# A change to a kernel

A Trainium2 kernel in raw Bass. Each change is traced through the code before it is run; then its result is given, and at the end why.

## The inputs

From the reference program:

~~~python
kernel_name = 'mk_conv_preact_d4_conv_nchw48_r2_64373b'
~~~

The reference program's inputs, by name, type and shape:

~~~text
x: float32 [4, 48, 128, 128]
L0_conv_qkv_w: float32 [144, 48, 1, 1]
L0_conv_dw_w: float32 [144, 1, 3, 3]
L0_conv_proj_w: float32 [48, 48, 1, 1]
L0_conv_temperature: float32 [1, 1, 1]
L1_conv_down_w: float32 [48, 48, 5]
L1_conv_down_b: float32 [48]
L1_conv_right_w: float32 [48, 48, 5]
L1_conv_right_b: float32 [48]
L1_conv_left_w: float32 [48, 48, 5]
L1_conv_left_b: float32 [48]
L2_conv_down_w: float32 [48, 48, 5]
L2_conv_down_b: float32 [48]
L2_conv_right_w: float32 [48, 48, 5]
L2_conv_right_b: float32 [48]
L2_conv_left_w: float32 [48, 48, 5]
L2_conv_left_b: float32 [48]
L3_conv_W1: float32 [48, 16]
L3_conv_b1: float32 [16]
L3_conv_gamma: float32 [8]
L3_conv_beta: float32 [8]
L3_conv_dw_w: float32 [8, 1, 3, 3]
L3_conv_dw_b: float32 [8]
L3_conv_pw_w: float32 [8, 8, 1, 1]
L3_conv_pw_b: float32 [8]
L3_conv_W2: float32 [8, 48]
L3_conv_b2: float32 [48]
~~~

## The kernel

This version passes the check below. Parts that the changes do not touch are left out, as marked.

~~~python
from contextlib import ExitStack
import concourse.bass as bass
from concourse import mybir
ALU = mybir.AluOpType
ACT = mybir.ActivationFunctionType
AX = mybir.AxisListType.X
F32 = mybir.dt.float32
ds = bass.ds
NB, C, H, W = 4, 48, 128, 128
HALF = 64
P = HALF + C
LO, HI = slice(0, C), slice(HALF, P)
K2, J2 = H // 2, W // 2
SUB = K2 * J2
IMG = 2 * SUB
COLS = NB * IMG
BN = 512
NSTAT = IMG // BN
GN_EPS = 1e-5
NORM_FLOOR_SQ = 1e-24
IN_ROWS = 16
IN_COLS = IN_ROWS * W
LOADS = H // IN_ROWS
BLK = 8
NBLK = K2 // BLK
ZSUB = (BLK + 2) * J2
PAIRS = 4 * NBLK
QK = 2 * C
STEPS = H - 1
PASSES = 4
CHUNK = 2048
NCH = COLS // CHUNK
PER = IMG // CHUNK
VCH = 2
V_COLS = 5120
TOK = 48
HID = 16
G = HID // 2
TCOLS = H * W * C // 128
TPAIRS = TCOLS // (2 * TOK)
GROUPS = TPAIRS // 4
GW = W + 2
WQ = 16
NQ = W // WQ
LN_EPS = 1e-5
TWO = 2
X_STATS = 1 + NB * LOADS
SLOTS = (0, 2, 5, 8, 11, 14)
N_CONST = 11
N_GATE = 6 + 2 * G
N_SCAN_DMA = 2 + 6 * 10
N_BAND = G * 3 * 5
ATT_LINKS = 8
MLP_LINKS = 10
EARLY = 10
class Chain:
    def __init__(self, eng, sem):
        self.eng, self.sem, self.links, self.turn = eng, sem, 0, None
    def enter(self, turn, rate):
        self.turn, self.rate, self.first = turn, rate, self.links
    def leave(self, turns):
        assert self.links == self.first + self.rate, (self.links - self.first, self.rate)
        self.links, self.turn = self.first + turns * self.rate, None
    def link(self, ins):
        ins.then_inc(self.sem, 1)
        self.links += 1
        self.eng.wait_ge(self.sem, self.links if self.turn is None else self.turn * self.rate + self.links)
def build(nc, x, qkv_t, v_w, dw_t, dw_v, proj_t, temp, scan_w, scan_b,
          w1, b1, gamma, beta, gdw, gdw_b, gpw_t, gpw_b, w2, b2,
          ident_c, group_half_c, group_flat_c, saved, flat, out):
    with ExitStack() as ctx:
        def sb(name, shape):
            return ctx.enter_context(nc.sbuf_tensor(name, shape, F32))
        def sem(name):
            return ctx.enter_context(nc.semaphore(name))
        image = sb("image", [128, COLS])
        identp = sb("identp", [128, 130])
        group_half = sb("group_half", [P, P])
# ... lines 79 to 92 left out
        work = sb("work", [128, 13300])
        ident = identp[:, 1:129]
        image5 = image[0:P, :].rearrange("p (b s k j) -> p b s k j", b=NB, s=2, k=K2)
        def cut(at, dims, parts=128):
            n = 1
            for m in dims:
                n *= m
            v = work[0:parts, at:at + n]
            if len(dims) == 2:
                v = v.rearrange("p (a b) -> p a b", a=dims[0])
            elif len(dims) == 3:
                v = v.rearrange("p (a b c) -> p a b c", a=dims[0], b=dims[1])
            return v
        rows_in = [band[0:P, :, :].rearrange("p a b -> p (a b)")[:, 0:IN_COLS], cut(13300 - IN_COLS, [IN_COLS], P)]
        blk_z = [cut(i * 2 * ZSUB, [2 * ZSUB], P) for i in range(2)]
        blk_n = [cut((2 + i) * 2 * ZSUB, [2 * ZSUB], P) for i in range(2)]
        at = 8 * ZSUB
        qkv_sb = cut(at, [3 * C], P)
        at += 3 * C
        qk_w = [cut(at + i * 6 * QK, [3, 2, QK], P) for i in range(2)]
        at += 12 * QK
        v_taps = cut(at, [9, P], C)
        at += 9 * P
        out_w = [cut(at + i * 3 * P, [3, P], P) for i in range(2)]
        at += 6 * P
        dw_sb = cut(at, [9, 3 * C], P)
        at += 27 * C
        gram = cut(at, [QK], QK)
        gram_d = cut(at + QK, [QK], QK)
        at += 2 * QK
        v_sb, proj_sb, logits, probs, probs_n, mix_t = (cut(at + i * C, [C], C) for i in range(6))
        ones = cut(at + 6 * C, [C], QK)
        at += 7 * C
        dwv_sb, temp_sb, col = cut(at, [9], C), cut(at + 9, [1], C), cut(at + 10, [8], QK)
# ... lines 127 to 132 left out
        back = [cut(i * CHUNK, [CHUNK], P) for i in range(PER)]
# ... lines 134 to 139 left out
        at = 1024
# ... lines 141 to 160 left out
        bank = [ctx.enter_context(nc.psum_tensor(f"bank{i}", [128, 512], F32)) for i in range(8)]
# ... lines 162 to 166 left out
        s_back_gap = sem("s_back_gap")
# ... lines 168 to 171 left out
        s_zero = sem("s_zero")
        s_border = sem("s_border")
        s_load = [sem(f"s_load{i}") for i in range(2)]
        s_split = sem("s_split")
        s_stat = sem("s_stat")
        s_dve = sem("s_dve")
        s_gn_v = sem("s_gn_v")
        s_gn_mm = sem("s_gn_mm")
        s_gn_std = sem("s_gn_std")
        s_gn = sem("s_gn")
        s_wts = sem("s_wts")
        s_stage = sem("s_stage")
        s_qk = sem("s_qk")
        s_qk_sb = sem("s_qk_sb")
        s_gram = sem("s_gram")
        s_sm_v = sem("s_sm_v")
        s_sm_a = sem("s_sm_a")
        s_sm_t = sem("s_sm_t")
        s_outw = sem("s_outw")
        s_conv = sem("s_conv")
        s_x1 = sem("s_x1")
        s_save = [sem(f"s_save{b}") for b in range(NB)]
        s_scan_w = sem("s_scan_w")
        s_scan_c = sem("s_scan_c")
        s_prod = [sem(f"s_prod{g}") for g in range(2)]
        s_state = [sem(f"s_state{g}") for g in range(2)]
# ... lines 198 to 228 left out
        def own_wait(eng, semaphore, value):
            value = eng.compute_val(value)
            eng.wait_ge(s_gap, 2)
            eng.wait_ge(semaphore, value)
        SCANS = [(True, False, 0, False), (False, False, 0, True), (True, True, 1, False), (False, True, 2, False)]
        def line(g, along_w, at):
            b = slice(2 * g, 2 * g + 2)
            return image5[:, b, at % 2, :, at // 2] if along_w else image5[:, b, at % 2, at // 2, :]
        def step_at(forward, n):
            return (n, n + 1) if forward else (STEPS - n, STEPS - 1 - n)
        def natural(eng, bp, q, m, a, half):
            src, lanes = (LO, HI)[half], (LO, HI)[a]
            o = nat[m % 2][lanes, :].rearrange("p (k s j q) -> p s k j q", k=BLK, s=2, j=J2)
            i0 = image5[src, ds(2 * bp + a, 1), :, ds(q * PER * BLK + m * BLK, BLK), :]
            i1 = back[m][src, a * 2 * BN:(a + 1) * 2 * BN]
            return eng.tensor_tensor(o[:, :, :, :, half], i0.rearrange("p b s k j -> p (b s) k j"),
                                     i1.rearrange("p (s k j) -> p s k j", s=2, k=BLK), ALU.add)
        def hidden_views(i):
            return (hid[:, i * 512:(i + 1) * 512].rearrange("p (g t c) -> p t g c", g=4, t=4),
                    bank[2 + i][:, :].rearrange("p (t g c) -> p t g c", t=4, g=4))
        TAPS = [(LO, 0, 0, 1), (LO, 1, 0, 0), (HI, 0, 0, 2), (HI, 1, 0, 1), (LO, 1, 1, 2), (HI, 0, 1, 0)]
        def conv_rows(sub):
            return [(0, 1, -1), (1, 0, 0), (2, 1, 0)] if sub == 0 else [(0, 0, 0), (1, 1, 0), (2, 0, 1)]
        @block.sync
        def _(sp):
            rows = x.rearrange("b c h w -> b c (h w)")
            sp.wait_ge(s_gap, 2)
            with sp.Fori(0, NB) as b:
                with sp.Fori(0, LOADS // 2) as q:
                    for m in range(2):
                        sp.wait_ge(s_split, b * LOADS + q * 2 + m + 1)
                        src = rows[ds(b, 1), :, ds(q * 2 * IN_COLS + m * IN_COLS, IN_COLS)]
                        sp.dma_start(rows_in[m][LO, :], src.rearrange("b c n -> (b c) n")).then_inc(s_load[m], 16)
                        src = rows[ds(b, 1), :, ds(q * 2 * IN_COLS + m * IN_COLS + 1, IN_COLS - 1)]
                        sp.dma_start(rows_in[m][HI, 0:IN_COLS - 1],
# ... lines 264 to 292 left out
            for i in range(2):
                sp.wait_ge(s_x1, TWO + (NB - 1) * 2 * NBLK + (i + 1) * NBLK)
                for half, rows in enumerate((LO, HI)):
                    dst, src = (v.rearrange("p (s n) -> p s n", s=2)[:, :, i * SUB // 2:(i + 1) * SUB // 2]
                                for v in (saved[0][half, :, (NB - 1) * IMG:], image[rows, (NB - 1) * IMG:]))
                    sp.dma_start(dst, src).then_inc(s_save[NB - 1], 16)
            for b in range(NB):
                sp.wait_ge(s_save[b], 64 if b == NB - 1 else 32)
            sp.wait_ge(s_back_gap, PER)
            def bring(c):
                for half, rows in enumerate((LO, HI)):
                    sp.dma_start(back[c % PER][rows, :],
                                 saved[0][half, :, c * CHUNK:(c + 1) * CHUNK]).then_inc(s_back[c % PER], 16)
            def save_columns(b, c0, c1):
                for half, rows in enumerate((LO, HI)):
                    sp.dma_start(saved[1][half, :, b * IMG + c0:b * IMG + c1],
                                 image[rows, b * IMG + c0:b * IMG + c1]).then_inc(s_save[b], 16)
            for c in range(PER):
                bring(c)
# ... lines 312 to 323 left out
            for b in range(NB):
                sp.wait_ge(s_save[b], 128 if b == NB - 1 else 64)
            with sp.Fori(0, NB // 2) as bp:
                with sp.Fori(0, NBLK // PER) as q:
                    for m in range(PER):
                        sp.wait_ge(s_res, bp * NBLK + PER * q + (m + 1))
                        sp.wait_ge(s_res_p, bp * NBLK + PER * q + (m + 1))
                        for half, rows in enumerate((LO, HI)):
                            kept_rows = saved[1][half].rearrange("p (b s n) -> p b s n", b=NB, s=2)
                            src = kept_rows[:, ds(2 * bp, 2), :, ds(q * PER * BN + m * BN, BN)]
                            sp.dma_start(back[m][rows, :].rearrange("p (a n) -> p a n", a=4),
                                         src.rearrange("p b s n -> p (b s) n")).then_inc(s_back[m], 16)
            for b in range(NB):
                for m in range(2):
# ... lines 338 to 343 left out
            def residual(b):
                sp.wait_ge(s_xn, b + 1)
                sp.dma_start(toks[:, b, :].rearrange("p (c w) -> p c w", c=C), grid[b]).then_inc(s_res3[b % 2], 16)
            residual(0)
            residual(1)
            for b in range(NB):
                if b + 2 < NB:
                    sp.wait_ge(s_b2, b + 1)
                    residual(b + 2)
                sp.wait_ge(s_add, TWO + (b + 1) * 2 * NQ)
                sp.dma_start(grid_out[b], toks[:, b, :].rearrange("p (c w) -> p c w", c=C)).then_inc(s_out, 16)
            sp.wait_ge(s_out, 16 * NB)
        @block.gpsimd
        def _(pool):
            pool_chain = Chain(pool, s_pool)
            def ms(v, value):
                pool_chain.link(nc.gpsimd.memset(v, value))
            for s, n in ((s_split, TWO), (s_qk_sb, TWO), (s_gram, TWO), (s_x1, TWO), (s_res, PER), (s_res_p, PER),
                         (s_conv, 2 * NBLK), (s_qk, 4), (s_swap, 1), (s_add, TWO), (s_flat[0], 32), (s_flat[1], 32)):
                pool.sem_inc(s, n)
            for m in range(2):
                nc.gpsimd.memset(rows_in[m][32:HALF, :], 0.0).then_inc(s_gap, 1)
            pool.wait_ge(s_gap, 2)
            for m in range(2):
                ms(blk_n[m], 0.0)
                nc.gpsimd.memset(blk_z[m], 0.0).then_inc(s_border, 1)
                pool.wait_ge(s_border, m + 1)
            ms(ones, 1.0)
            ms(zero_row, 0.0)
            ms(qk_w[0], 0.0)
            ms(qk_w[1], 0.0)
            ms(v_taps, 0.0)
            ms(out_w[0], 0.0)
            nc.gpsimd.memset(out_w[1], 0.0).then_inc(s_zero, 1)
            pool.wait_ge(s_zero, 1)
            ms(scan_bias[:, :], 0.0)
            nc.gpsimd.memset(scan_wt[:, :, :, :], 0.0).then_inc(s_scan_w, 1)
            pool.wait_ge(s_scan_w, 1)
            pool.wait_ge(s_split, TWO + NB * LOADS)
            pool.wait_ge(s_const, 16 * N_CONST)
            pool.wait_ge(s_gate_w, 16 * N_GATE)
            n = 0
            for c in range(G):
                for dx in range(3):
                    for dy in range(3):
                        tap = gdw_sb[:, c * 9 + dy * 3 + dx:c * 9 + dy * 3 + dx + 1]
                        if dy:
                            pool.wait_ge(s_band, n)
                            ins = nc.gpsimd.tensor_scalar(band_tmp[dy - 1], identp[:, dy:dy + 128], tap, None, ALU.mult)
                            ins.then_inc(s_band, 1)
                            pool.wait_ge(s_band, n + 1)
                            nc.gpsimd.tensor_tensor(band[:, c * 3 + dx, :], band[:, c * 3 + dx, :], band_tmp[dy - 1],
                                                    ALU.add).then_inc(s_band, 1)
                            n += 2
                        else:
                            nc.gpsimd.tensor_scalar(band[:, c * 3 + dx, :], identp[:, 0:128], tap, None,
                                                    ALU.mult).then_inc(s_band, 1)
                            n += 1
            assert n == N_BAND
            for g in range(2):
                pool.wait_ge(s_state[g], 1)
            pool.wait_ge(s_band, N_BAND)
            for m in range(PER):
                nc.gpsimd.memset(back[m][32:HALF, :], 0.0).then_inc(s_back_gap, 1)
            pool.wait_ge(s_back_gap, PER)
            pool.wait_ge(s_swap, 6 * K2 + 1)
            for g in range(2):
                pool.wait_ge(s_state[g], PASSES * STEPS + 1)
            with pool.Fori(0, NB) as b:
                for m in range(VCH, PER):
                    pool.wait_ge(s_back[m], b * 32 + 32)
                    dst = image[0:P, ds(b * IMG + m * CHUNK, CHUNK)]
                    nc.gpsimd.tensor_tensor(dst, dst, back[m], ALU.add).then_inc(s_kept_p, 1)
            pool.wait_ge(s_swap, 2 * 6 * K2 + 1)
            for g in range(2):
                pool.wait_ge(s_state[g], 2 * (PASSES * STEPS + 1))
            with pool.Fori(0, NB // 2) as bp:
                with pool.Fori(0, NBLK // PER) as q:
                    for m in range(PER):
                        pool.wait_ge(s_back[m], bp * (NBLK * 8) + q * 32 + (32 * NB + 32))
                        pool.wait_ge(s_flat[m % 2], bp * (NBLK * 16) + q * 64 + (m // 2 * 32 + 32))
                        natural(nc.gpsimd, bp, q, m, 1, 1).then_inc(s_res_p, 1)
            pool.wait_ge(s_flat[0], 32 + 32 * NCH // 2)
            pool.wait_ge(s_flat[1], 32 + 32 * NCH // 2)
            ms(w1_sb, 0.0)
            ms(n_pad, 0.0)
            for m in range(2):
                nc.gpsimd.memset(x_t[m][96:128, :], 1.0).then_inc(s_gate_zero, 1)
            pool.wait_ge(s_gate_zero, 2)
            pool.dma_start(w1_sb[0:TOK, 0:HID], w1).then_inc(s_gate_const, 16)
# ... lines 434 to 436 left out
            pool.wait_ge(s_band, N_BAND)
            nc.gpsimd.tensor_copy(s1[:, 0:WQ], ident[:, 0:WQ]).then_inc(s_band, 1)
            n = N_BAND + 1
            for c in range(1, G):
# ... lines 441 to 457 left out
        def _(act):
# ... lines 459 to 464 left out
            for dst, src in consts:
                act.dma_start(dst, src).then_inc(s_const, 16)
            def split(c):
                m, b, k0 = c % 2, c // LOADS, c % LOADS * BLK
                act.wait_ge(s_load[m], 32 * (c // 2 + 1))
                src = rows_in[m].rearrange("p (k s j q) -> p s k j q", k=BLK, s=2, j=J2)[:, :, :, :, 0]
                nc.scalar.copy(image5[:, b, :, k0:k0 + BLK, :], src).then_inc(s_split, 1)
            for c in range(LOADS):
                split(c)
            def deviation(r, c0=0, c1=NB):
                act.wait_ge(s_gn_v, 3 * r + 3)
                nc.scalar.activation(gn_std[:, c0:c1], gn_var[:, c0:c1], ACT.Sqrt).then_inc(s_gn_std, 1)
            deviation(0, 0, 1)
            def stage(b, n, m):
                for sub in range(2):
                    kk0, rows = 1 - sub, BLK + 1
                    top = isinstance(n, int) and n == 0 and sub == 1
                    bottom = isinstance(n, int) and n == NBLK - 1 and sub == 0
                    if top or bottom:
                        o = sub * ZSUB + (0 if top else BLK + 1) * J2
                        nc.scalar.copy(blk_z[m][:, o:o + J2], zero_row)
                        nc.scalar.copy(blk_n[m][:, o:o + J2], zero_row)
                        rows = BLK
                        kk0 += top
                    for buf, part, d, e in ((blk_z, slice(0, P), (0, J2), (0, J2)),
                                            (blk_n, LO, (0, J2 - 1), (1, J2)), (blk_n, HI, (1, J2), (0, J2 - 1))):
                        dst = buf[m][part, sub * ZSUB + kk0 * J2:sub * ZSUB + (kk0 + rows) * J2]
                        src = image5[part, ds(b, 1), sub, ds(n * BLK - 1 + kk0, rows), e[0]:e[1]]
                        last = nc.scalar.activation(dst.rearrange("p (k j) -> p k j", j=J2)[:, :, d[0]:d[1]],
                                                    src.rearrange("p b k j -> p (b k) j"), ACT.Identity,
                                                    bias=gn_shift[part, ds(b, 1)], scale=gn_scale[part, ds(b, 1)])
                last.then_inc(s_stage, 1)
            def norms(b):
                act.wait_ge(s_sm_v, 5 * b + 1)
                nc.scalar.activation(col[:, 2:3], col[:, 1:2], ACT.Sqrt).then_inc(s_sm_a, 1)
            def exponentials(b):
                act.wait_ge(s_sm_v, 5 * b + 3)
                nc.scalar.activation(probs, logits, ACT.Exp, bias=col[0:C, 5:6],
                                     accum_out=col[0:C, 6:7]).then_inc(s_sm_a, 1)
# ... lines 504 to 513 left out
            with act.Fori(0, NB - 1) as b:
                for n in range(2):
                    own_wait(act, s_conv, b * 2 * NBLK + (2 * NBLK - 2 + 2 * n))
                    own_wait(act, s_qk, b * PAIRS + (PAIRS + 4 * n))
                    stage(b + 1, n, n)
                norms(b)
                own_wait(act, s_qk, b * PAIRS + (PAIRS + 8))
                stage(b + 1, 2, 0)
                exponentials(b)
                own_wait(act, s_qk, b * PAIRS + (PAIRS + 12))
                stage(b + 1, 3, 1)
                with act.Fori(2, NBLK // 2 - 1) as h:
                    for u in range(2):
                        own_wait(act, s_qk, b * PAIRS + 8 * h + (PAIRS + 4 * u))
                        stage(b + 1, 2 * h + u, u)
                for n in range(NBLK - 2, NBLK):
                    own_wait(act, s_qk, b * PAIRS + (PAIRS + 4 * n))
                    stage(b + 1, n, n % 2)
                for n in range(2):
                    own_wait(act, s_qk, b * PAIRS + (2 * PAIRS + 4 * n))
                    stage(b, n, n)
                with act.Fori(1, NBLK // 2 - 1) as h:
                    for u in range(2):
                        own_wait(act, s_conv, b * 2 * NBLK + 4 * h + (2 * NBLK + 2 * u - 2))
                        stage(b, 2 * h + u, u)
                for n in range(NBLK - 2, NBLK):
                    own_wait(act, s_conv, b * 2 * NBLK + (2 * NBLK + 2 * n - 2))
                    stage(b, n, n % 2)
            def normalise(layer, b, c0, c1):
                act.wait_ge(s_gn, 2 * layer + 3 + b // 2)
                act.wait_ge(s_save[b], (layer + 1) * (64 if b == NB - 1 else 32))
                v = image[0:P, b * IMG + c0:b * IMG + c1]
                return nc.scalar.activation(v, v, ACT.Identity, bias=gn_shift[0:P, b:b + 1],
                                            scale=gn_scale[0:P, b:b + 1])
            norms(NB - 1)
            exponentials(NB - 1)
            for n in range(NBLK):
                act.wait_ge(s_conv, (NB - 1 if n < 2 else NB) * 2 * NBLK + 2 * n - 2)
                stage(NB - 1, n, n % 2)
                if n == 1:
                    deviation(2, 0, 2)
                elif n < 6 and n:
                    last = normalise(0, n // 2 - 1, n % 2 * SUB, (n % 2 + 1) * SUB)
            last.then_inc(s_state[0], 1)
            def exchange(along_w, i, n):
                def part(rows, s):
                    v = image5[rows, :, s, :, ds(i, 1)] if along_w else image5[rows, :, s, ds(i, 1), :]
                    return v.rearrange("p b k j -> p b (k j)")
                own_wait(act, s_swap, n + 1)
                nc.scalar.copy(swap_tmp[HI], part(LO, 1)).then_inc(s_swap, 1)
                own_wait(act, s_swap, n + 2)
                nc.scalar.copy(part(LO, 1), part(HI, 0)).then_inc(s_swap, 1)
                own_wait(act, s_swap, n + 3)
                nc.scalar.copy(part(HI, 0), swap_tmp[HI]).then_inc(s_swap, 1)
            for layer in range(2):
                if layer:
                    deviation(2 * layer + 2, 0, 2)
                    for b in range(2):
                        last = normalise(layer, b, 0, IMG)
                    last.then_inc(s_state[0], 1)
                deviation(2 * layer + 3, 2, NB)
                normalise(layer, NB - 1, V_COLS, IMG).then_inc(s_tail, 1)
# ... lines 576 to 583 left out
                for g in range(2):
                    act.wait_ge(s_state[g], layer * (PASSES * STEPS + 1) + 1 + 2 * STEPS)
                exchange(False, 0, n0 + 3 * (K2 - 2))
                exchange(False, K2 - 1, n0 + 3 * (K2 - 1))
# ... lines 588 to 593 left out
                for g in range(2):
                    act.wait_ge(s_state[g], (layer + 1) * (PASSES * STEPS + 1))
                exchange(True, 0, n0 + 3 * (K2 - 1))
            rows = flat.rearrange("b (c n) -> b c n", c=C)
            with act.Fori(0, NB // 2) as bp:
                with act.Fori(0, NBLK // PER) as q:
                    for m in range(PER):
                        act.wait_ge(s_res, bp * NBLK + PER * q + (PER + m + 1))
                        act.wait_ge(s_res_p, bp * NBLK + PER * q + (PER + m + 1))
                        for i, part in enumerate((LO, HI)):
                            dst = rows[ds(2 * bp + i, 1), :, ds(q * PER * CHUNK + m * CHUNK, CHUNK)]
                            act.dma_start(dst.rearrange("b c n -> (b c) n"), nat[m % 2][part, :]).then_inc(s_flat[m % 2], 16)
            deviation(6)
            def take_tokens(b, g):
                act.wait_ge(s_xt_p, b * GROUPS + (g + 1))
                nc.scalar.copy(x_t[0][0:96, :], bank[0][0:96, :]).then_inc(s_xt_a, 1)
            def gelu_twice(b):
                for i in range(4):
                    act.wait_ge(s_hid, b * GROUPS + 4 * (i + 1))
                    nc.scalar.activation(hid_t[:, i * 512:(i + 1) * 512], bank[2 + i][:, :], ACT.Gelu).then_inc(s_gelu, 1)
                act.wait_ge(s_gelu, b * 5 + 4)
                nc.scalar.activation(hid_t, hid_t, ACT.Gelu).then_inc(s_gelu, 1)
            def take_turned(b, first, dst):
                for i in range(2):
                    act.wait_ge(s_gt_p, b * 8 + (first + i))
                    nc.scalar.copy(dst[:, i * 512:(i + 1) * 512], bank[i][:, :]).then_inc(s_gt_a, 1)
            def mlp(b, more):
                for i in range(2):
# ... lines 622 to 644 left out
            mlp(NB - 1, False)
        @block.tensor
        def _(pe):
            mm = nc.tensor.matmul
            def group_sums(r, parts, groups, c0=0, c1=NB):
                pe.wait_ge(s_gn_v, 3 * r + 1)
                mm(bank_gn[0:parts, c0:c1], groups, mean_var[0:parts, c0:c1, 0], start=True, stop=True).then_inc(s_gn_mm, 1)
                pe.wait_ge(s_gn_v, 3 * r + 2)
                mm(bank_gn[0:parts, NB + c0:NB + c1], groups, gn_sq[0:parts, c0:c1], start=True, stop=True).then_inc(s_gn_mm, 1)
            pe.wait_ge(s_const, 16 * N_CONST)
            group_sums(0, P, group_half[:, :], 0, 1)
            pe.wait_ge(s_wts, 1)
            def query_keys(stages, pairs, slots, gram_free):
                def conv_pair(i):
                    n, sub, kp = i // 4, (i // 2) % 2, 2 * (i % 2)
                    if i % 4 == 0:
                        pe.wait_ge(s_stage, stages + (n + 1))
                    pe.wait_ge(s_qk_sb, pairs + (i + 1))
                    for c in range(2):
                        dst = bank[i % 2][:, c * 2 * QK:(c + 1) * 2 * QK]
                        prods = [(buf, dy, s, dk) for buf in range(2) for dy, s, dk in conv_rows(sub)]
                        for t, (buf, dy, s, dk) in enumerate(prods):
                            o = s * ZSUB + (1 + 2 * (kp + c) + dk) * J2
                            last = mm(dst, (blk_z, blk_n)[buf][n % 2][:, o:o + 2 * J2],
                                      qk_w[buf][:, dy].rearrange("p a b -> p (a b)"),
                                      start=(t == 0), stop=(t == len(prods) - 1))
                    last.then_inc(s_qk, 1)
                def gram_pair(i):
                    pe.wait_ge(s_qk_sb, pairs + (i + 1 + TWO))
                    if i == 0:
                        gram_free()
                    for c in range(4):
                        v = qk_sb[i % 2][:, c * QK:(c + 1) * QK]
                        last = mm(bank_gram[0:QK, 0:QK], v, v, start=(i == 0 and c == 0),
                                  stop=(i == PAIRS - 1 and c == 3))
                    last.then_inc(s_gram, 1)
                for i in range(PAIRS + 1):
                    if i < PAIRS:
                        conv_pair(i)
                    if i:
                        gram_pair(i - 1)
                    if i in slots:
                        slots[i]()
            def key_norms(b):
                own_wait(pe, s_sm_v, 5 * b + 2)
                mm(bank_small[0:C, 0:C], ones, gram_d[:, C:QK], start=True, stop=True).then_inc(s_sm_t, 1)
            def mixing(b):
                own_wait(pe, s_sm_v, 5 * b + 4)
                mm(bank_small[0:C, 64:64 + C], probs_n, proj_sb, start=True, stop=True).then_inc(s_sm_t, 1)
            def tap_weights(b):
                pe.wait_ge(s_sm_v, 5 * b + 5)
                for t in range(9):
                    last = mm(bank_wt[0:P, t * C:(t + 1) * C], v_taps[:, t, :], mix_t, start=True, stop=True)
                last.then_inc(s_sm_t, 1)
            def output_conv(b, stages, behind_first=None):
                pe.wait_ge(s_outw, b + 1)
                for n in range(NBLK):
                    pe.wait_ge(s_stage, stages + (n + 1))
                    for sub in range(2):
                        pe.wait_ge(s_x1, b * 2 * NBLK + (2 * n + sub + 1))
                        prods = [(buf, dy, s, dk) for buf in range(2) for dy, s, dk in conv_rows(sub)]
                        for t, (buf, dy, s, dk) in enumerate(prods):
                            o = s * ZSUB + (1 + dk) * J2
                            last = mm(bank_out[sub][0:P, :], out_w[buf][:, dy, :],
                                      (blk_z, blk_n)[buf][n % 2][:, o:o + BLK * J2],
                                      start=(t == 0), stop=(t == len(prods) - 1))
                        last.then_inc(s_conv, 1)
                    if n == 0 and behind_first:
                        behind_first()
            query_keys(0, 0, {PAIRS - 2: lambda: group_sums(1, P, group_half[:, :], 1, NB)}, lambda: None)
            with pe.Fori(0, NB - 1) as b:
                query_keys(b * 2 * NBLK + NBLK, b * PAIRS + PAIRS,
                           {SLOTS[2] - 1: lambda: key_norms(b), SLOTS[4] - 1: lambda: mixing(b),
                            SLOTS[5] - 1: lambda: tap_weights(b)},
                           lambda: pe.wait_ge(s_sm_v, 5 * b + 1))
                output_conv(b, b * 2 * NBLK + 2 * NBLK)
            key_norms(NB - 1)
            mixing(NB - 1)
            tap_weights(NB - 1)
            output_conv(NB - 1, (2 * NB - 1) * NBLK, lambda: group_sums(2, P, group_half[:, :], 0, 2))
            def step(layer, done, scan, n):
                forward, along_w, kind, _ = SCANS[scan]
                at, _ = step_at(forward, n)
                wt = scan_wt[:, 3 * layer + kind]
                for g in range(2):
                    pe.wait_ge(s_state[g], done + (layer * (PASSES * STEPS + 1) + 1))
                    src = line(g, along_w, at)
                    dst = bank[g][0:P, 0:2 * J2].rearrange("p (b j) -> p b j", b=2)
                    mm(dst, wt[:, 1], src, start=True, stop=False)
                    mm(dst[:, :, 1:J2], wt[:, 0], src[:, :, 0:J2 - 1], start=False, stop=False)
                    mm(dst[:, :, 0:J2 - 1], wt[:, 2], src[:, :, 1:J2], start=False, stop=True).then_inc(s_prod[g], 1)
            for layer in range(2):
                if layer:
# ... lines 738 to 750 left out
                def turn_tokens(g):
                    if g >= 2:
                        pe.wait_ge((s_xt_a, s_xt_v)[g % 2], b * (GROUPS // 2) + g // 2)
                    for t in range(4):
                        o = (4 * g + t) * 2 * TOK
                        last = nc.tensor.transpose(bank[g % 2][0:2 * TOK, t * 128:(t + 1) * 128],
                                                   xn[:, o:o + 2 * TOK], ident)
                    last.then_inc(s_xt_p, 1)
                def hidden(g):
                    pe.wait_ge((s_xt_a, s_xt_v)[g % 2], b * (GROUPS // 2) + (g // 2 + 1))
                    if after and g % 8 == 0:
                        pe.wait_ge((s_hid_a, s_hid_v)[g // 8], b * 2)
                    lanes = slice(g % 4 * 2 * HID, (g % 4 + 1) * 2 * HID)
                    last = mm(bank[2 + g // 4][lanes, :], w1_sb, x_t[g % 2][0:97, :], start=True, stop=True)
                    last.then_inc(s_hid, 1)
# ... lines 766 to 770 left out
            def mlp(b, more):
# ... lines 772 to 781 left out
                for q in range(NQ):
                    last = nc.tensor.transpose(bank[q // 4][:, q % 4 * 128:(q % 4 + 1) * 128],
                                               spm[:, q * 128:(q + 1) * 128], ident)
                    if q % 4 == 3:
                        last.then_inc(s_gt_p, 1)
                pe.wait_ge(s_add, b * 2 * NQ + TWO)
                pe.wait_ge(s_ln_a, b * 2 + 2)
                for c in range(G):
# ... lines 790 to 825 left out
        def _(dve):
# ... lines 827 to 829 left out
            stat6 = stats[:, :].rearrange("p (b n) -> p b n", b=NB)
            def take_stats(parts, b, c, src):
                dst = stat6[0:parts, ds(b, 1), ds(c * 6, 6)].rearrange("p b n -> p (b n)")
                return v.bn_stats(dst, src)
            def group_norm(r, parts, n_stat, c0=0, c1=NB):
                p, c = slice(0, parts), slice(c0, c1)
                for b in range(c0, c1):
                    last = v.bn_aggr(mean_var[p, b, :], stat6[p, b, 0:6 * n_stat])
                last.then_inc(s_gn_v, 1)
                dve.wait_ge(s_gn_mm, 2 * r + 1)
                link(v.tensor_copy(gn_mean[p, c], bank_gn[p, c]))
                link(v.tensor_tensor(gn_off[p, c], mean_var[p, c, 0], gn_mean[p, c], ALU.subtract))
                link(v.tensor_tensor(gn_sq[p, c], gn_off[p, c], gn_off[p, c], ALU.mult))
                v.tensor_tensor(gn_sq[p, c], gn_sq[p, c], mean_var[p, c, 1], ALU.add).then_inc(s_gn_v, 1)
                dve.wait_ge(s_gn_mm, 2 * r + 2)
                v.tensor_scalar(gn_var[p, c], bank_gn[p, NB + c0:NB + c1], GN_EPS, None, ALU.add).then_inc(s_gn_v, 1)
                dve.wait_ge(s_gn_std, r + 1)
                link(v.reciprocal(gn_scale[p, c], gn_std[p, c]))
                v.scalar_tensor_tensor(out=gn_shift[p, c], in0=gn_mean[p, c], scalar=-1.0, in1=gn_scale[p, c],
                                       op0=ALU.mult, op1=ALU.mult).then_inc(s_gn, 1)
                dve.wait_ge(s_gn, r + 1)
            v.memset(gn_std[:, :], 1.0)
            v.memset(gn_var[:, :], 1.0).then_inc(s_stat, 1)
            dve.wait_ge(s_const, 16 * N_CONST)
            dve.wait_ge(s_zero, 1)
            for rows, pos, buf, dx in TAPS:
                for dy in range(3):
                    v.tensor_tensor(qk_w[buf][rows, dy, pos, :], qkv_sb[rows, 0:QK], dw_sb[rows, dy * 3 + dx, 0:QK],
                                    ALU.mult)
            for t in range(9):
                for cols in (LO, HI):
                    last = v.tensor_scalar(v_taps[:, t, cols], v_sb, dwv_sb[:, t:t + 1], None, ALU.mult)
            last.then_inc(s_wts, 1)
            def x_stats(c):
                dve.wait_ge(s_split, c + 1 + TWO)
                for s in range(2):
                    at = c // LOADS * IMG + s * SUB + c % LOADS * BN
                    last = take_stats(P, c // LOADS, c % LOADS * 2 + s, image[0:P, at:at + BN])
                last.then_inc(s_stat, 1)
            for c in range(LOADS):
                x_stats(c)
            dve.wait_ge(s_stat, 1 + LOADS)
            group_norm(0, P, NSTAT, 0, 1)
            def take_pair(pairs, i):
                dve.wait_ge(s_qk, pairs + (i + 1 + 4))
                dve.wait_ge(s_gram, pairs + (i + 1))
                v.tensor_copy(qk_sb[i % 2], bank[i % 2][:, 0:4 * QK]).then_inc(s_qk_sb, 1)
            def softmax_step(b, t):
                if t == 0:
                    dve.wait_ge(s_gram, b * PAIRS + (PAIRS + TWO))
                    link(v.tensor_copy(gram, bank_gram[0:QK, 0:QK]))
                    link(v.tensor_tensor(gram_d, gram, ident[0:QK, 0:QK], ALU.mult))
                    link(v.tensor_reduce(col[:, 0:1], gram_d, AX, ALU.add))
                    v.tensor_scalar(col[:, 1:2], col[:, 0:1], NORM_FLOOR_SQ, None, ALU.max).then_inc(s_sm_v, 1)
                elif t == 1:
                    dve.wait_ge(s_sm_a, 2 * b + 1)
                    link(v.reciprocal(col[:, 3:4], col[:, 2:3]))
                    v.tensor_scalar(gram_d, ident[0:QK, 0:QK], col[:, 3:4], None, ALU.mult).then_inc(s_sm_v, 1)
                elif t == 2:
                    dve.wait_ge(s_sm_t, 3 * b + 1)
                    link(v.scalar_tensor_tensor(out=logits, in0=gram[0:C, C:QK], scalar=col[0:C, 3:4],
                                                in1=bank_small[0:C, 0:C], op0=ALU.mult, op1=ALU.mult))
                    link(v.tensor_scalar(logits, logits, temp_sb, None, ALU.mult))
                    link(v.tensor_reduce(col[0:C, 4:5], logits, AX, ALU.max))
                    v.tensor_scalar(col[0:C, 5:6], col[0:C, 4:5], -1.0, None, ALU.mult).then_inc(s_sm_v, 1)
                elif t == 3:
                    dve.wait_ge(s_sm_a, 2 * b + 2)
                    link(v.reciprocal(col[0:C, 7:8], col[0:C, 6:7]))
                    v.tensor_scalar(probs_n, probs, col[0:C, 7:8], None, ALU.mult).then_inc(s_sm_v, 1)
                elif t == 4:
                    dve.wait_ge(s_sm_t, 3 * b + 2)
                    v.tensor_copy(mix_t, bank_small[0:C, 64:64 + C]).then_inc(s_sm_v, 1)
                else:
                    dve.wait_ge(s_sm_t, 3 * b + 3)
                    taps = bank_wt[:, 0:9 * C].rearrange("p (y x c) -> p y x c", y=3, x=3)
                    for rows, pos, buf, dx in TAPS:
                        last = v.tensor_copy(out_w[buf][rows, :, (LO, HI)[pos]], taps[rows, :, dx, :])
                    last.then_inc(s_outw, 1)
            def add_block(b, n, staged):
                for sub in range(2):
                    dve.wait_ge(s_conv, b * 2 * NBLK + 2 * n + (2 * NBLK + sub + 1))
                    if staged is not None:
                        dve.wait_ge(s_stage, staged)
                    dst = image5[:, ds(b, 1), sub, ds(n * BLK, BLK), :].rearrange("p b k j -> p (b k j)")
                    v.tensor_tensor(dst, dst, bank_out[sub][0:P, :], ALU.add).then_inc(s_x1, 1)
                    dve.wait_ge(s_x1, b * 2 * NBLK + 2 * n + (sub + 1 + TWO))
                    last = take_stats(P, b, 2 * n + sub, dst)
                return last
            for i in range(PAIRS):
                take_pair(0, i)
                if 1 <= i <= (NB - 1) * LOADS:
                    x_stats(LOADS + i - 1)
                if i == PAIRS - 3:
                    dve.wait_ge(s_stat, X_STATS)
                    group_norm(1, P, NSTAT, 1, NB)
            with dve.Fori(0, NB - 1) as b:
                chain.enter(b, ATT_LINKS)
                for i in range(PAIRS):
                    take_pair(b * PAIRS + PAIRS, i)
                    if i in SLOTS:
                        softmax_step(b, SLOTS.index(i))
                with dve.Fori(0, NBLK - 1) as n:
                    add_block(b, n, b * 2 * NBLK + n + (2 * NBLK + 2))
                add_block(b, NBLK - 1, None).then_inc(s_stat, 1)
                chain.leave(NB - 1)
            for t in range(len(SLOTS)):
                softmax_step(NB - 1, t)
            dve.wait_ge(s_stat, X_STATS + 2)
            group_norm(2, P, NSTAT, 0, 2)
            for n in range(NBLK):
                last = add_block(NB - 1, n, (2 * NB - 1) * NBLK + n + 2 if n < NBLK - 1 else None)
            last.then_inc(s_stat, 1)
            def step(layer, done, scan, n):
                forward, along_w, kind, ahead = SCANS[scan]
                _, at = step_at(forward, n)
                src = (at - 1) % H if ahead else at
                for g in range(2):
                    dve.wait_ge(s_prod[g], done + (layer * PASSES * STEPS + 1))
                    prod = bank[g][0:P, 0:2 * J2].rearrange("p (b j) -> p b j", b=2)
                    v.scalar_tensor_tensor(out=line(g, along_w, at), in0=prod,
                                           scalar=scan_bias[:, 3 * layer + kind:3 * layer + kind + 1],
                                           in1=line(g, along_w, src), op0=ALU.add, op1=ALU.add).then_inc(s_state[g], 1)
            for layer in range(2):
                if layer:
                    for pair in range(2):
                        with dve.Fori(2 * pair, 2 * pair + 2) as b:
                            for m in range(VCH):
                                dve.wait_ge(s_back[m], b * 32 + 32)
                                dst = image[0:P, ds(b * IMG + m * CHUNK, CHUNK)]
                                v.tensor_tensor(dst, dst, back[m], ALU.add).then_inc(s_kept_v, 1)
                            for m in range(PER):
                                if m < VCH:
# ... lines 962 to 964 left out
                                for c in range(4):
                                    last = take_stats(P, b, m * 4 + c, image[0:P, ds(b * IMG + (m * CHUNK + c * BN), BN)])
                            last.then_inc(s_stat, 1)
                        if pair == 0:
                            dve.wait_ge(s_stat, X_STATS + NB + 2)
                            group_norm(4, P, NSTAT, 0, 2)
                dve.wait_ge(s_stat, X_STATS + (1 + layer) * NB)
                group_norm(2 * layer + 3, P, NSTAT, 2, NB)
                for b, n in ((2, IMG), (3, V_COLS)):
                    dve.wait_ge(s_save[b], (layer + 1) * (64 if b == NB - 1 else 32))
                    cols = image[0:P, b * IMG:b * IMG + n]
                    last = v.tensor_scalar(cols, cols, gn_scale[0:P, b:b + 1], gn_shift[0:P, b:b + 1],
                                           ALU.mult, ALU.add)
                last.then_inc(s_state[1], 1)
                dve.wait_ge(s_scan_c, 16 * N_SCAN_DMA)
                for scan in range(PASSES):
# ... lines 981 to 983 left out
                for g in range(2):
                    dve.wait_ge(s_state[g], (layer + 1) * (PASSES * STEPS + 1))
            with dve.Fori(0, NB // 2) as bp:
                with dve.Fori(0, NBLK // PER) as q:
# ... lines 988 to 993 left out
            for b in range(NB):
                dve.wait_ge(s_tok[b], 16)
                for c in range(TCOLS // BN):
                    last = take_stats(128, b, c, toks[:, b, c * BN:(c + 1) * BN])
            last.then_inc(s_stat, 1)
            dve.wait_ge(s_stat, X_STATS + 2 * NB + 1)
            group_norm(6, 128, TCOLS // BN)
            per_w = [128, W, G]
# ... lines 1002 to 1007 left out
            def affine(b):
                v.tensor_scalar(xn, toks[:, ds(b, 1), :].rearrange("p b n -> p (b n)"), gn_scale[:, ds(b, 1)],
                                gn_shift[:, ds(b, 1)], ALU.mult, ALU.add).then_inc(s_xn, 1)
            def take_tokens(b, g):
                dve.wait_ge(s_xt_p, b * GROUPS + (g + 1))
                v.tensor_copy(x_t[1][0:96, :], bank[1][0:96, :]).then_inc(s_xt_v, 1)
# ... lines 1014 to 1086 left out
def kernel(**inputs):
# ... lines 1088 to 1117 left out
    aps = {k: nc.dram_tensor(f"in_{k}", t.shape, F32, kind="ExternalInput").ap() for k, t in arrays.items()}
    saved = [nc.dram_tensor(f"saved{i}", (2, C, COLS), F32).ap() for i in range(2)]
    flat = nc.dram_tensor("flat_rows", (NB, C * H * W), F32).ap()
    out = nc.dram_tensor("out_0", (NB, C, H, W), F32, kind="ExternalOutput").ap()
# ... lines 1122 to 1125 left out
~~~

## The check

Each version is built for the chip and then run in the instruction-level simulator with its race detector on. The run must end, and the outputs must be finite and agree with the reference within bounds. A version can fail by a data race, a semaphore race, a deadlock, NaN or inf, wrong values, a read of memory that it has not written, or a refusal by the build. The simulator fills memory that was never written with NaN and refuses most reads of bytes that still belong to an earlier tile. The race detector takes semaphore waits and drains, with what follows from them, as order. Queue order serves between TensorE's matmuls and transposes, except in the row-tile case below; on another engine it does not order a compute instruction's write after an earlier compute instruction's read, whatever the distance. It also counts as data races, when nothing orders them, two engines on one PSUM bank and 32-partition quadrant, reads included; two matmuls from different row tiles of one tiling mode into one bank and quadrant; and two Pool instructions in which different Q7 cores both read or both write the same 16 partitions, the cores being counted from each operand's start partition. A wait on an engine's compute instruction covers its earlier compute instructions. Most reads of SBUF or PSUM bytes last written under another tensor's name are refused, padding included.

## Change 1, to the kernel above

~~~diff
--- before.py
+++ after.py
@@ -106,11 +106,14 @@
         rows_in = [band[0:P, :, :].rearrange("p a b -> p (a b)")[:, 0:IN_COLS], cut(13300 - IN_COLS, [IN_COLS], P)]
         blk_z = [cut(i * 2 * ZSUB, [2 * ZSUB], P) for i in range(2)]
         blk_n = [cut((2 + i) * 2 * ZSUB, [2 * ZSUB], P) for i in range(2)]
+        blk_2 = [r.rearrange("p (e s n) -> p e s n", e=2, s=2) for r in rows_in]
         at = 8 * ZSUB
         qkv_sb = cut(at, [3 * C], P)
         at += 3 * C
         qk_w = [cut(at + i * 6 * QK, [3, 2, QK], P) for i in range(2)]
         at += 12 * QK
+        qk_w2 = cut(at, [2, QK], P)
+        at += 2 * QK
         v_taps = cut(at, [9, P], C)
         at += 9 * P
         out_w = [cut(at + i * 3 * P, [3, P], P) for i in range(2)]
@@ -181,6 +184,7 @@
         s_gn = sem("s_gn")
         s_wts = sem("s_wts")
         s_stage = sem("s_stage")
+        s_pack = sem("s_pack")
         s_qk = sem("s_qk")
         s_qk_sb = sem("s_qk_sb")
         s_gram = sem("s_gram")
@@ -372,6 +376,7 @@
             ms(zero_row, 0.0)
             ms(qk_w[0], 0.0)
             ms(qk_w[1], 0.0)
+            ms(qk_w2, 0.0)
             ms(v_taps, 0.0)
             ms(out_w[0], 0.0)
             nc.gpsimd.memset(out_w[1], 0.0).then_inc(s_zero, 1)
@@ -379,7 +384,11 @@
             ms(scan_bias[:, :], 0.0)
             nc.gpsimd.memset(scan_wt[:, :, :, :], 0.0).then_inc(s_scan_w, 1)
             pool.wait_ge(s_scan_w, 1)
-            pool.wait_ge(s_split, TWO + NB * LOADS)
+            for g in range(2):
+                pool.wait_ge(s_state[g], 1)
+            for m in range(PER):
+                nc.gpsimd.memset(back[m][32:HALF, :], 0.0).then_inc(s_back_gap, 1)
+            pool.wait_ge(s_back_gap, PER)
             pool.wait_ge(s_const, 16 * N_CONST)
             pool.wait_ge(s_gate_w, 16 * N_GATE)
             n = 0
@@ -400,12 +409,7 @@
                                                     ALU.mult).then_inc(s_band, 1)
                             n += 1
             assert n == N_BAND
-            for g in range(2):
-                pool.wait_ge(s_state[g], 1)
             pool.wait_ge(s_band, N_BAND)
-            for m in range(PER):
-                nc.gpsimd.memset(back[m][32:HALF, :], 0.0).then_inc(s_back_gap, 1)
-            pool.wait_ge(s_back_gap, PER)
             pool.wait_ge(s_swap, 6 * K2 + 1)
             for g in range(2):
                 pool.wait_ge(s_state[g], PASSES * STEPS + 1)
@@ -545,12 +549,13 @@
                 v = image[0:P, b * IMG + c0:b * IMG + c1]
                 return nc.scalar.activation(v, v, ACT.Identity, bias=gn_shift[0:P, b:b + 1],
                                             scale=gn_scale[0:P, b:b + 1])
-            norms(NB - 1)
-            exponentials(NB - 1)
             for n in range(NBLK):
-                act.wait_ge(s_conv, (NB - 1 if n < 2 else NB) * 2 * NBLK + 2 * n - 2)
+                act.wait_ge(s_conv, NB * 2 * NBLK + 2 * n - 2)
                 stage(NB - 1, n, n % 2)
-                if n == 1:
+                if n == 0:
+                    norms(NB - 1)
+                    exponentials(NB - 1)
+                elif n == 1:
                     deviation(2, 0, 2)
                 elif n < 6 and n:
                     last = normalise(0, n // 2 - 1, n % 2 * SUB, (n % 2 + 1) * SUB)
@@ -654,20 +659,27 @@
             pe.wait_ge(s_const, 16 * N_CONST)
             group_sums(0, P, group_half[:, :], 0, 1)
             pe.wait_ge(s_wts, 1)
-            def query_keys(stages, pairs, slots, gram_free):
+            def query_keys(stages, pairs, slots, gram_free, packed):
                 def conv_pair(i):
                     n, sub, kp = i // 4, (i // 2) % 2, 2 * (i % 2)
                     if i % 4 == 0:
                         pe.wait_ge(s_stage, stages + (n + 1))
+                        if packed is not None:
+                            pe.wait_ge(s_pack, packed + (n + 1))
                     pe.wait_ge(s_qk_sb, pairs + (i + 1))
                     for c in range(2):
                         dst = bank[i % 2][:, c * 2 * QK:(c + 1) * 2 * QK]
-                        prods = [(buf, dy, s, dk) for buf in range(2) for dy, s, dk in conv_rows(sub)]
+                        prods = [(buf, dy, s, dk) for buf in range(2) for dy, s, dk in conv_rows(sub)
+                                 if packed is None or buf == 0 or dy == 2]
                         for t, (buf, dy, s, dk) in enumerate(prods):
                             o = s * ZSUB + (1 + 2 * (kp + c) + dk) * J2
                             last = mm(dst, (blk_z, blk_n)[buf][n % 2][:, o:o + 2 * J2],
                                       qk_w[buf][:, dy].rearrange("p a b -> p (a b)"),
-                                      start=(t == 0), stop=(t == len(prods) - 1))
+                                      start=(t == 0), stop=(packed is None and t == len(prods) - 1))
+                        for side in range(0 if packed is None else 2):
+                            o = (kp + c) * 2 * J2
+                            last = mm(dst[:, side * QK:(side + 1) * QK], blk_2[n % 2][:, side, sub, o:o + 2 * J2],
+                                      qk_w2[:, side, :], start=False, stop=(side == 1))
                     last.then_inc(s_qk, 1)
                 def gram_pair(i):
                     pe.wait_ge(s_qk_sb, pairs + (i + 1 + TWO))
@@ -711,12 +723,13 @@
                         last.then_inc(s_conv, 1)
                     if n == 0 and behind_first:
                         behind_first()
-            query_keys(0, 0, {PAIRS - 2: lambda: group_sums(1, P, group_half[:, :], 1, NB)}, lambda: None)
+            query_keys(0, 0, {PAIRS - 2: lambda: group_sums(1, P, group_half[:, :], 1, NB)}, lambda: None, None)
             with pe.Fori(0, NB - 1) as b:
                 query_keys(b * 2 * NBLK + NBLK, b * PAIRS + PAIRS,
                            {SLOTS[2] - 1: lambda: key_norms(b), SLOTS[4] - 1: lambda: mixing(b),
                             SLOTS[5] - 1: lambda: tap_weights(b)},
-                           lambda: pe.wait_ge(s_sm_v, 5 * b + 1))
+                           lambda: pe.wait_ge(s_sm_v, 5 * b + 1),
+                           b * NBLK)
                 output_conv(b, b * 2 * NBLK + 2 * NBLK)
             key_norms(NB - 1)
             mixing(NB - 1)
@@ -856,6 +869,9 @@
                 for dy in range(3):
                     v.tensor_tensor(qk_w[buf][rows, dy, pos, :], qkv_sb[rows, 0:QK], dw_sb[rows, dy * 3 + dx, 0:QK],
                                     ALU.mult)
+            for side, dx in ((0, 0), (1, 2)):
+                for dy, rows in enumerate((LO, HI)):
+                    v.tensor_tensor(qk_w2[rows, side, :], qkv_sb[rows, 0:QK], dw_sb[rows, dy * 3 + dx, 0:QK], ALU.mult)
             for t in range(9):
                 for cols in (LO, HI):
                     last = v.tensor_scalar(v_taps[:, t, cols], v_sb, dwv_sb[:, t:t + 1], None, ALU.mult)
@@ -905,7 +921,15 @@
                     for rows, pos, buf, dx in TAPS:
                         last = v.tensor_copy(out_w[buf][rows, :, (LO, HI)[pos]], taps[rows, :, dx, :])
                     last.then_inc(s_outw, 1)
-            def add_block(b, n, staged):
+            def pack(stages, n):
+                dve.wait_ge(s_stage, stages + (n + 1))
+                for side, src in ((0, HI), (1, LO)):
+                    rows = blk_n[n % 2][src, :].rearrange("p (s n) -> p s n", s=2)
+                    v.tensor_copy(blk_2[n % 2][HI, side], rows[:, :, J2:(BLK + 1) * J2])
+                    v.tensor_copy(blk_2[n % 2][LO, side, 0], rows[:, 1, 0:BLK * J2])
+                    last = v.tensor_copy(blk_2[n % 2][LO, side, 1], rows[:, 0, J2:(BLK + 1) * J2])
+                last.then_inc(s_pack, 1)
+            def add_block(b, n, staged, between=None):
                 for sub in range(2):
                     dve.wait_ge(s_conv, b * 2 * NBLK + 2 * n + (2 * NBLK + sub + 1))
                     if staged is not None:
@@ -914,6 +938,8 @@
                     v.tensor_tensor(dst, dst, bank_out[sub][0:P, :], ALU.add).then_inc(s_x1, 1)
                     dve.wait_ge(s_x1, b * 2 * NBLK + 2 * n + (sub + 1 + TWO))
                     last = take_stats(P, b, 2 * n + sub, dst)
+                    if between and sub == 0:
+                        between()
                 return last
             for i in range(PAIRS):
                 take_pair(0, i)
@@ -922,15 +948,18 @@
                 if i == PAIRS - 3:
                     dve.wait_ge(s_stat, X_STATS)
                     group_norm(1, P, NSTAT, 1, NB)
+            pack(NBLK, 0)
             with dve.Fori(0, NB - 1) as b:
                 chain.enter(b, ATT_LINKS)
                 for i in range(PAIRS):
                     take_pair(b * PAIRS + PAIRS, i)
+                    if i % 4 == 2 and i // 4 < NBLK - 1:
+                        pack(b * 2 * NBLK + NBLK, i // 4 + 1)
                     if i in SLOTS:
                         softmax_step(b, SLOTS.index(i))
                 with dve.Fori(0, NBLK - 1) as n:
                     add_block(b, n, b * 2 * NBLK + n + (2 * NBLK + 2))
-                add_block(b, NBLK - 1, None).then_inc(s_stat, 1)
+                add_block(b, NBLK - 1, None, lambda: pack(b * 2 * NBLK + 3 * NBLK, 0)).then_inc(s_stat, 1)
                 chain.leave(NB - 1)
             for t in range(len(SLOTS)):
                 softmax_step(NB - 1, t)
~~~

### Trace

1. The hunks in order.
- `blk_2` views `rows_in` (one in `band`, one in the `work` tail) as `[P,2,2,512]`. `qk_w2` takes 192 columns of `work`, and the later cuts shift.
- New semaphore `s_pack`, and a new Pool memset of `qk_w2`.
- Pool's `s_split` wait goes. The `s_state` waits and the `back` gap memsets move ahead of the band code.
- ACT's last image: new `s_conv` thresholds, and `norms`/`exponentials` move behind stage 0.
- PE `query_keys` gains `packed`, an `s_pack` wait, a filtered product list and two half-width matmuls.
- DVE writes `qk_w2`. `pack` is defined and is called before the loop, inside it, and between the halves of the last `add_block`.

2. Space. The cuts run: 8*640=5120, +144=5264, +1152=6416, `qk_w2` to 6608, `v_taps` to 7616, `out_w` to 8288, `dw_sb` to 9584, gram to 9776, the small tiles to 10112, then 18 columns to about 10130. `rows_in[1]` starts at 11252. Lines 127 to 132 are left out, so the rest of the 1122-column gap cannot be summed. `zero_row` alone takes a small part.

3. Are the packed values the same convolution? `blk_n` HI at j holds column 2j-1, and TAPS uses it as `(HI, 0, 1, 0)`: output pos 0, dx 0. LO holds column 2j+2, used as `(LO, 1, 1, 2)`: pos 1, dx 2. `pack` has `(0, HI), (1, LO)`, the weights have `((0, 0), (1, 2))`, and the output slice is `side * QK`. These agree.
Rows: for sub 0, dy 0 has s=1, dk=-1, so slots start at 0, which is `rows[:, 1, 0:BLK * J2]`. For sub 1, dy 0 has s=0, dk=0, slots from 1, which is `rows[:, 0, J2:(BLK + 1) * J2]`. dy 1 has s=sub, dk=0, slots from 1: the HI copy. Weights put dy 0 in LO and dy 1 in HI. The kept `buf == 0 or dy == 2` leaves four full products plus two packed ones, so every tap occurs once.

4. Bounds and PSUM. The largest o is 3*128=384, ending at 512. The first full product has start=True over 192 columns and the side products add onto 96 columns each, so every column has its bit set. The c=1 start clears the bank's bits, but c=0 is complete by then and its data stays. No product that writes side 0's columns has `stop`; the `stop` is on the side 1 product in the same bank. The Trainium skill says `last_mm` behaves as 0x0, so that has no effect on the sums. Contraction runs over 112 rows, with output on 128 partitions.

5. Could `blk_2` rows 48 to 63 be NaN? `nc.gpsimd.memset(rows_in[m][32:HALF, :], 0.0)` fills all 2048 columns, and the loads touch only LO and HI. `pack` writes LO and HI completely. `qk_w2` is memset before `s_zero`, which DVE awaits before writing LO and HI. `s_wts` sits on a later DVE instruction, so PE sees them.

6. Counts. `s_stage`: the prologue gives 8; each trip gives 8 for image b+1 and then 8 for image b. First `pack(NBLK, 0)` waits 9, stage(1,0). Trip b=0, i=2 waits 10 for n=1; i=26 waits 16 for n=7. The trip's last pack waits 25, stage(2,0) of b=1. Trip b=2 waits 57: the loops give 56, and the final stage(3,0) gives 57.
`s_pack`: 1+7=8 for the first image, 9 for block 0 of the next, which PE asks as `b * NBLK + 1`. The last pack makes 25 and nobody needs it.

7. Deadlock at b=2? DVE stands in add_block(2,7) after sub 0, waiting 57. ACT's n=0 waits `s_conv` 64-2=62, which is 16+32+14, block 6 of image 2. The `s_x1` increments that PE needs for that, DVE has given. The stage comes before `norms(NB - 1)`, so ACT does not first wait on DVE. Had the old order stayed, ACT and DVE would have waited on each other; the move resolves it.
For b=0, stage(2,0) waits `s_conv` 30 = 16+14 and `s_qk` 64 of the 68 reached. Free as well.

8. Deadlock inside a trip? DVE i=2 packs block 1, whose stage precedes `norms(b)`. At i=6 it packs block 2: ACT needs `s_sm_v` 5b+1, given at i=0, and `s_qk` for block 0. At i=10 it packs block 3, behind `exponentials(b)`, which needs 5b+3 from i=5. That in turn needs `key_norms` at PE i=4, behind conv_pair(4), which waits pack 1 from DVE i=2. The order moves forward. PE conv_pair(28) waits pack 7 from DVE i=26; take_pair(26) needs pair 26 and gram 24, both issued earlier.

9. WAR on `blk_n`: can ACT overwrite while DVE packs? Stage(b+1,2) waits `s_qk` b*32+40, block 0's four pairs. PE issued those after `s_pack` for block 0, so the read is covered. Stage(b,0) waits block 6's pairs likewise. The useless last pack reads `blk_n[0]`; ACT overwrites it at n=2 with `s_conv` 66. PE reaches that only after `s_outw` 4, a later DVE instruction.

10. WAR on `blk_2`: pack n runs after take_pair(4n-2), while block n-2's readers end at pair 4n-5. Pack 0 for the next image comes after all 32 pairs were taken. The first pack comes after `x_stats` waited all `s_split`, so ACT's reads of `rows_in` and the DMA loads are complete.

11. ACT thresholds: n=0 62, n=1 64 (block 7 of image 2), n=2 66 (block 0 of image 3). Each frees the buffer being restaged. `deviation(2)` at n=1 still follows the exponentials, and `output_conv` n=0 finds stage 57.

12. Pool. The band code overwrites `rows_in[0]`, now `blk_2[0]`. Waits on `s_state[0]` and `s_state[1]` precede it. `last.then_inc(s_state[0], 1)` belongs to the n=5 normalise, so it leaves ACT stages 6 and 7 uncovered. `s_state[1]` follows DVE's last add_blocks, hence `s_conv` 80 and those stages. PE reads of `blk_2` are covered by DVE's `s_qk` waits. So the gap memsets and the later `bring` find the old work region dead, `out_w` up to 8288 included.
The removed `s_split` wait is implied by the same chain. `band_tmp` is declared in left-out lines; it coexisted with attention before. The printed waits on `s_band` are in Pool's own stream, so delaying it creates no visible cycle.

13. Operands and links. The cross-half copies have one SBUF input, 48 partitions, starts 0 or 64. The `qk_w2` products take both inputs from the same rows. `pack` adds no chain links, so `ATT_LINKS` 8 still holds. `s_pack` has one incrementer.

14. Weighing. No printed line leaves a fault. The riskiest new access is the last trip's pack of `blk_n[0]`, closed for progress by stage 0 before `norms(NB - 1)` and for overwriting by `s_outw`. The unseen placement of tiles behind the 192-column shift remains. The forecast is a pass.

Verdict before the run: it passes the check (chance of passing: 87 in 100).

### Result

The version passed the check.

## Why change 1 passed

A near version failed with a data race:

~~~text
RaceCondition: Single-core race (core 0)
WRITE(work) without proper synchronization with prior op READ(work) which is PE instruction #2351, but this WRITE is only synchronized with PE instructions through #2349.
Prior Instruction I-3868 :  PE Matmult out=[dt.float32@bank5_set:[[512, 112], [1, 512]]] in=[dt.float32@work_set+64:[[13300, 112], [1, 512]], dt.float32@work_set+7728:[[13300, 112], [1, 112]]] start_tensor_calc=False stop_tensor_calc=False tile_size=(128, 128) tile_position=(0, 0) 
[cut]
~~~

From that version to this one:

~~~diff
--- before.py
+++ after.py
@@ -551,5 +551,5 @@
                                             scale=gn_scale[0:P, b:b + 1])
             for n in range(NBLK):
-                act.wait_ge(s_conv, (NB - 1 if n < 2 else NB) * 2 * NBLK + 2 * n - 2)
+                act.wait_ge(s_conv, NB * 2 * NBLK + 2 * n - 2)
                 stage(NB - 1, n, n % 2)
                 if n == 0:
~~~

The last image's staging was the easiest place to break. `stage(NB - 1, 0, 0)` rewrites `blk_z[0]` and `blk_n[0]`, which the output convolution of image 2, block 6 reads last. Before the change, `norms(NB - 1)` and `exponentials(NB - 1)` ran first. Their `s_sm_v` waits (16 and 18) follow DVE's last `add_block` of image 2, so every read was finished and the weak threshold 46 did no harm.

The new `pack` inside that `add_block` needs stage 57, so the stage had to move ahead of `norms`, and that cover is gone. Now `act.wait_ge(s_conv, NB * 2 * NBLK + 2 * n - 2)` waits for 62 = 16 + 32 + 14, which is block 6 with both halves. DVE's wait before that pack allows it, so no cycle arises.

The near version asks for 46 at n=0. ACT's strongest earlier wait was 60, the end of block 5. The message fits. The read at `work_set+64` is `blk_z[0]` with o=64, and 7728 is `out_w[0]` at dy 1 (7616 + 112). That is the second product of a sub 0 group, so the cover through #2349 ends just before the group. The pair is likely block 6 of image 2 against ACT's stage 0; the writer is cut from the message. The deciding rule, from the check's text, is that only semaphore waits, drains and what follows from them order PE's read before ACT's write.

On a chip. No chip run of this version is shown, and a pass in the simulator leaves that open.

The trace in hindsight. The forecast was right. Steps 7 and 11 decided it: 62 is block 6 of image 2, `s_conv` 64 is block 7, 66 is block 0 of image 3, and stage 57 comes before `norms(NB - 1)`. Step 7 treated the move mainly as a matter of progress. It did not say that the old order had also protected the buffers, which the near run shows; step 11 still closed that risk with the right counts. Step 2 left the tail of `work` open, and step 12 the placement of `band_tmp`, both on left-out lines; the pass settles these doubts for the simulator only.

To carry over. When a staging write is moved ahead of other waits on its engine, list what those waits had ordered and recount the write's own threshold against the last reader of that buffer.
